# A change to a kernel

A Trainium2 kernel in raw Bass. Each change is traced through the code before it is run; then its result is given, and at the end why.

## The inputs

From the reference program:

~~~python
kernel_name = 'mk_gnn_resnorm_d4_gnn_r32_96f92c'
~~~

The reference program's inputs, by name, type and shape:

~~~text
x: float32 [50000, 128]
src: int32 [25000]
dst: int32 [25000]
edge_attr_128: float32 [25000, 128]
L0_gnn_W: float32 [128, 128]
L0_gnn_b: float32 [128]
L0_gnn_gamma: float32 [128]
L0_gnn_beta: float32 [128]
L1_gnn_weight: float32 [128, 128]
L1_gnn_bias: float32 [128]
L2_gnn_Wq: float32 [128, 128]
L2_gnn_bq: float32 [128]
L2_gnn_Wk: float32 [128, 128]
L2_gnn_bk: float32 [128]
L2_gnn_Wv: float32 [128, 128]
L2_gnn_bv: float32 [128]
L2_gnn_Wo: float32 [128, 128]
L2_gnn_bo: float32 [128]
L2_gnn_Wc: float32 [128, 8]
L2_gnn_bc: float32 [8]
L2_gnn_W1: float32 [128, 512]
L2_gnn_b1: float32 [512]
L2_gnn_W2: float32 [512, 128]
L2_gnn_b2: float32 [128]
L2_gnn_g1: float32 [128]
L2_gnn_be1: float32 [128]
L2_gnn_g2: float32 [128]
L2_gnn_be2: float32 [128]
L3_gnn_W: float32 [128, 128]
L3_gnn_b: float32 [128]
L3_gnn_alpha: float32 []
L3_gnn_gamma: float32 [128]
L3_gnn_beta: float32 [128]
~~~

## The kernel

This version passes the check below. Parts that the changes do not touch are left out, as marked.

~~~python
from contextlib import ExitStack
import concourse.bass as bass
from concourse import mybir
F32 = mybir.dt.float32
BF16 = mybir.dt.bfloat16
I32 = mybir.dt.int32
ALU = mybir.AluOpType
ACT = mybir.ActivationFunctionType
AX = mybir.AxisListType
P = 128
D = 128
N = 50000
E = 25000
NH = 8
HD = D // NH
T = 200
EP = T * P
TB = 100
GT = 4
EG = T // GT
NJ = 8
NG = N // (P * NJ)
TAILP = (N - NG * P * NJ) // NJ
NCOL = (NG + 1) * NJ
# ... lines 25 to 28 left out
def after(n, k=1):
# ... lines 30 to 35 left out
    def sb(self, stack, name, shape, dt=F32):
        return stack.enter_context(self.nc.sbuf_tensor(name, shape, dt))
    def ps(self, stack, name, shape, dt=F32):
        return stack.enter_context(self.nc.psum_tensor(name, shape, dt))
# ... lines 40 to 50 left out
        rows = k.sb(st, "ids_rows_i", [TB, 2, 2, P], I32)
# ... lines 52 to 62 left out
        stored = k.sem(st, "ids_stored")
# ... lines 64 to 158 left out
        table = [k.ps(st, f"cnt_table{a}", [P, 512]) for a in range(2)]
# ... lines 160 to 216 left out
def paced(eng, k, sem, value):
    eng.wait_ge(sem, value)
    eng.sem_inc(k.paces, 1)
def rank_phase(k):
    nc = k.nc
    with ExitStack() as st:
        row_b = k.sb(st, "rank_row_b", [P, 2, 2, GT * P])
# ... lines 224 to 234 left out
        rank = k.sb(st, "rank_rank", [P, 2 * GT], I32)
        load_s = k.sb(st, "rank_payload_slot", [P, 2 * GT, 4], I32)
        table = k.ps(st, "rank_table", [P, 512])
        look = [k.ps(st, f"rank_look{b}", [P, 2, 512]) for b in range(2)]
# ... lines 239 to 246 stand in the diff
            @block.sync
            def _(sp):
                with sp.Fori(0, EG // 2) as i:
                    for u in range(2):
                        g = i * 2 + u
                        sp.wait_ge(s["row_free"], after(g))
# ... lines 253 to 257 left out
            def _(pool):
                nc.gpsimd.iota(eid[:, :], pattern=[[P, T]], base=0, channel_multiplier=1).then_inc(s["numbered"], 1)
                with pool.Fori(0, EG // 2) as i:
                    for u in range(2):
                        paced(pool, k, s["ranked"], after(i * 2 + u, GT))
                        for j in range(GT):
                            q = u * GT + j
                            nc.gpsimd.indirect_dma_start(
# ... lines 266 to 272 stand in the diff
                dve.wait_ge(s["numbered"], 1)
                nc.vector.memset(load4[:, :, 3], 0)
                nc.vector.tensor_copy(load4[:, :, 2], eid[:, :])
                for a in range(2):
                    nc.vector.tensor_copy(load4[:, :, a], k.id_col[:, 0, a, :]).then_inc(s["filled"], 1)
                dve.wait_ge(s["filled"], 2)
                dve.sem_inc(s["row_free"], 2)
# ... lines 280 to 301 left out
                        dve.sem_inc(s["row_free"], 1)
# ... lines 303 to 365 left out
        same = k.sb(st, tag + "_same", [P, T])
# ... lines 367 to 440 left out
def segment_sum_phase(k, order, table, width, index, dest, tag, weigh, project=None, bias=None):
    nc = k.nc
    with ExitStack() as st:
        rows = k.sb(st, tag + "_rows", [P, 2, GT, width])
        index_s = k.sb(st, tag + "_index", [P, 2, GT], I32)
        last_s = k.sb(st, tag + "_last", [P, 2, GT], I32)
        row_b = k.sb(st, tag + "_row_b", [P, 2, GT, P])
        same = k.sb(st, tag + "_same", [P, 2, GT, P])
        cross = k.sb(st, tag + "_cross", [P, 2, GT, P])
        vals = k.sb(st, tag + "_vals", [P, 2, GT, D]) if weigh else rows
        sums = k.sb(st, tag + "_sums", [P, 2, GT, D])
        acc = [k.ps(st, f"{tag}_acc{j}", [P, 512]) for j in range(GT)]
        if project is not None:
            turned_sb = k.sb(st, tag + "_turned_sb", [P, 2, GT, P])
            sent = k.sb(st, tag + "_sent", [P, 2, GT, D])
            pt = [k.ps(st, f"{tag}_pt{u}", [P, GT, P]) for u in range(2)]
            pp = [k.ps(st, f"{tag}_pp{u}", [P, GT, D]) for u in range(2)]
        else:
            sent = sums
        names = ["index", "rows_free", "row_ready0", "row_ready1", "row_free", "masks", "masks_free",
# ... lines 461 to 469 stand in the diff
            @block.sync
            def _(sp):
                with sp.Fori(0, EG // 2) as i:
                    for u in range(2):
                        g = i * 2 + u
                        sp.wait_ge(s["row_free"], after(g))
# ... lines 476 to 479 left out
            def _(pool):
                pool.sem_inc(s["sent_free"], 2)
                with pool.Fori(0, EG // 2) as i:
                    for u in range(2):
# ... lines 484 to 490 left out
                        for j in range(GT):
                            nc.gpsimd.indirect_dma_start(
                                out=rows[:, u, j, :], out_offset=None, in_=table,
                                in_offset=bass.IndirectOffsetOnAxis(ap=index_s[:, u, j:j + 1], axis=0))\
                                .then_inc(s[f"got{u}"], 16)
                    for u in range(2):
                        paced(pool, k, s["project_copied" if project is not None else "copied"],
                              after(i * 2 + u) if project is not None else after(i * 2 + u, GT) + 1)
                        for j in range(GT):
                            nc.gpsimd.indirect_dma_start(
                                out=dest, out_offset=bass.IndirectOffsetOnAxis(ap=last_s[:, u, j:j + 1], axis=0),
# ... lines 502 to 508 stand in the diff
                nc.vector.memset(sums[:, 1, GT - 1, :], 0.0).then_inc(s["start"], 1)
                dve.wait_ge(s["start"], 1)
                dve.sem_inc(s["row_free"], 2)
                if weigh:
                    dve.sem_inc(s["rows_free"], 2)
                with dve.Fori(0, EG // 2) as i:
                    for u in range(2):
# ... lines 516 to 518 left out
                        cols = [c[:, bass.ds(g * GT, GT)].unsqueeze(2).broadcast_to([P, GT, P])
                                for c in (order.id_col, order.prev_col)]
                        nc.vector.tensor_tensor(same[:, u, :, :], row_b[:, u, :, :], cols[0], ALU.is_equal)
                        nc.vector.tensor_tensor(cross[:, u, :, :], row_b[:, u, :, :], cols[1],
# ... lines 523 to 529 stand in the diff
                            dve.sem_inc(s["rows_free"], 1)
            @block.scalar
            def _(act):
                act.sem_inc(s["copied"], 1)
                with act.Fori(0, EG // 2) as i:
                    for u in range(2):
                        g = i * 2 + u
                        for j in range(GT):
                            if j == 0:
                                act.wait_ge(s["sent_free"], after(g))
# ... lines 540 to 550 left out
            def _(pe):
# ... lines 552 to 555 left out
                with pe.Fori(0, EG // 2) as i:
                    for u in range(2):
                        g = i * 2 + u
                        pe.wait_ge(s["masks"], after(g))
# ... lines 560 to 566 stand in the diff
                            before = sums[:, u, j - 1, :] if j else sums[:, 1 - u, GT - 1, :]
                            pe.wait_ge(s["copied"], g * GT + j + 1)
                            mm = nc.tensor.matmul(acc[j][:, 0:D], cross[:, u, j, :], before, start=False, stop=True)
                            mm.then_inc(s["summed"], 1)
                        pe.wait_ge(s["summed"], after(g, GT))
# ... lines 572 to 574 left out
                        if project is not None:
                            pe.wait_ge(s["copied"], after(g, GT) + 1)
# ... lines 577 to 588 left out
        stored = k.sem(st, "zero_stored")
# ... lines 590 to 601 left out
    def __init__(self, id_row, id_col, prev_col, last_idx, payload=None, eid=None, cap_own=None, cap_far=None,
                 last_cap=None):
        self.id_row, self.id_col, self.prev_col, self.last_idx = id_row, id_col, prev_col, last_idx
        self.payload, self.eid, self.cap_own, self.cap_far, self.last_cap = payload, eid, cap_own, cap_far, last_cap
class Chain:
    def __init__(self, eng, sem, steps):
        self.eng, self.sem, self.steps = eng, sem, steps
    def begin(self, n):
        self.n, self.count = n, 0
    def link(self, ins):
        self.count += 1
        ins.then_inc(self.sem, 1)
# ... lines 614 to 627 stand in the diff
        for m in (most, most + 1):
# ... lines 629 to 635 stand in the diff
    return table[at, :].rearrange("(p j) d -> p j d", p=p)
class Linear:
    def __init__(self, k, st, tag, weight, bias=None, cols=NJ, out=None, spare=None):
        self.k, self.weight, self.bias, self.cols = k, weight, bias, cols
# ... lines 640 to 644 left out
        self.copied = k.sem(st, tag + "_copied")
        self.made = k.sem(st, tag + "_made")
        self.free = k.sem(st, tag + "_free")
# ... lines 648 to 674 left out
    def __init__(self, k, st, tag, cols=NJ, eps=EPS, factor=1.0, slots=2):
# ... lines 676 to 737 left out
        self.free = k.sem(st, tag + "_free")
# ... lines 739 to 743 left out
    def load(self, sp, n, i, u, p):
        sp.wait_ge(self.free, n + 1)
        sp.dma_start(self.x[0:p, u, :, :], node_rows(self.k.x, n, p)).then_inc(self.ready[u], 16)
        sp.dma_start(self.agg[0:p, u, :, :], node_rows(self.k.agg, n, p)).then_inc(self.ready[u], 16)
# ... lines 748 to 775 left out
        acc = k.ps(st, "mom_acc", [P, 512])
# ... lines 777 to 842 left out
                pe.sem_inc(s["summed"], 1)
# ... lines 844 to 857 left out
        got = k.sem(st, "const_got")
# ... lines 859 to 912 left out
                def store(what, c, rows):
                    def stage(n, i, u, p):
                        sp.wait_ge(s["normed" if c == 0 else "scaled"], n + 1)
                        sp.dma_start(node_rows(k.layer1, n, p, 2 * D)[:, :, c * D:(c + 1) * D], rows[0:p, u, :, :])\
                          .then_inc(s[f"{what}_stored{u}"], 16)
                    return stage
# ... lines 919 to 932 left out
                dve.sem_inc(s["reduced"], 1)
# ... lines 934 to 948 left out
                def reduce(n, i, u, p):
                    dve.wait_ge(s["squared"], n + 1)
                    nc.vector.tensor_reduce(length[0:p, u, 0, :],
                                            square[0:p, :, :].rearrange("p j (h d) -> p (j h) d", h=NH), AX.X,
                                            ALU.add).then_inc(s["reduced"], 1)
# ... lines 954 to 1015 left out
        ends = k.sb(st, "rs_ends", [P, 2, T])
# ... lines 1017 to 1068 left out
def exchange_phase(k, tag):
    nc = k.nc
    with ExitStack() as st:
        part = k.sb(st, tag + "_part", [TB, 2, 2, D])
        total = k.sb(st, tag + "_total", [TB, 2, 2, D])
        ps = [k.ps(st, f"{tag}_ps{a}", [P, 2, D]) for a in range(2)]
        s = {x: k.sem(st, f"{tag}_{x}") for x in ("got", "made", "out", "put")}
        with nc.Block() as block:
# ... lines 1077 to 1093 left out
            def _(pe):
                pe.wait_ge(s["got"], 64)
                for a in range(2):
                    for out in range(2):
                        for b in range(2):
                            last = nc.tensor.matmul(ps[a][0:TB, out, :], k.handed[:, a, b, out * TB:(out + 1) * TB],
# ... lines 1100 to 1349 stand in the diff
CE = CT * P
Q = NH * CH
# ... lines 1352 to 1359 left out
        ps = k.ps(st, "aw_ps", [P, 512])
# ... lines 1361 to 1385 left out
def scores_phase(k, o):
    nc = k.nc
    C = 2 * GT
    with ExitStack() as st:
        rows = k.sb(st, "sc_rows", [P, 2, C, 2 * D])
        index_s = k.sb(st, "sc_index", [P, 2, 2, GT], I32)
# ... lines 1392 to 1398 left out
        terms = k.sb(st, "sc_terms", [P, GT, D])
        dots = k.sb(st, "sc_dots", [P, GT, NH])
# ... lines 1401 to 1404 left out
        names = ["index", "free", "attr0", "attr1", "attr_tail", "attr_free", "added", "normed", "turned", "copied",
# ... lines 1406 to 1413 stand in the diff
            @block.sync
            def _(sp):
                edge_attr = k.a["edge_attr_128"]
                def put(g, i, u):
# ... lines 1418 to 1445 left out
            def _(pool):
                with pool.Fori(0, EG // 2) as i:
                    for u in range(2):
# ... lines 1449 to 1453 left out
                        for c in range(2):
                            for j in range(GT):
                                nc.gpsimd.indirect_dma_start(
                                    out=rows[:, u, c * GT + j, :], out_offset=None, in_=k.layer1,
                                    in_offset=bass.IndirectOffsetOnAxis(ap=index_s[:, u, c, j:j + 1], axis=0))\
                                    .then_inc(k.gathered[u], 16)
            @block.vector
            def _(dve):
                norm.prepare(dve)
                nc.vector.memset(attr[:, :, :, :], 0.0).then_inc(s["cleared"], 1)
                dve.wait_ge(s["cleared"], 1)
# ... lines 1465 to 1471 stand in the diff
                    dve.sem_inc(s["free"], 1)
# ... lines 1473 to 1475 left out
                def score(g, i, u):
                    dve.wait_ge(s["query"], g + 1)
                    nc.vector.tensor_tensor(terms[:, :, :], query[:, :, :], out_ps[1][:, :, :],
                                            ALU.mult).then_inc(s["product"], 1)
                    dve.wait_ge(s["product"], g + 1)
# ... lines 1481 to 1498 left out
                def values(g, i, u):
                    act.wait_ge(s["made"], g + 2)
                    act.wait_ge(s["scored"], g + 1)
                    nc.scalar.activation(query[:, :, :], out_ps[0][:, :, :], ACT.Copy).then_inc(s["query"], 1)
                    act.wait_ge(s["value_free"], g + 1)
                    nc.scalar.activation(value[:, u, :, :], out_ps[2][:, :, :], ACT.Copy).then_inc(s["value"], 1)
                act.sem_inc(s["copied"], 1)
# ... lines 1506 to 1553 left out
        def sb(name, shape, dt=F32):
            return k.sb(st, "sm_" + name, shape, dt)
# ... lines 1556 to 1560 left out
        score = sb("score", [Q, CE])
        p = sb("p", [Q, CE])
        run = sb("run", [Q, 2, CE])
# ... lines 1564 to 1569 left out
        end_ps = k.ps(st, "sm_end_ps", [P, 512])
# ... lines 1571 to 1602 left out
                    v.tensor_copy(score[:, kt * P:(kt + 1) * P], t_ps[0:Q, kt % 4, :]).then_inc(s["copied"], 1)
# ... lines 1604 to 1698 left out
                    nc.tensor.transpose(end_ps[0:1, 0:Q], col[:, 0:1], k.ident[0:Q, 0:Q]).then_inc(s["ends"], 1)
# ... lines 1700 to 1711 left out
        rows = k.sb(st, "fill_rows", [P, NJ, D])
        load_constants(k, [(rows[:, j, :], row.partition_broadcast(P)) for j in range(NJ)])
        stored = k.sem(st, "fill_stored")
# ... lines 1715 to 1727 left out
        def sb(name, shape):
            return k.sb(st, "tf_" + name, shape)
# ... lines 1730 to 1732 left out
        both = sb("both", [P, 2, NJ, 2 * D])
# ... lines 1734 to 1756 left out
                def load(n, i, u, p):
                    sp.wait_ge(s["free"], n + 1)
                    sp.dma_start(both[0:p, u, :, :], node_rows(k.layer1, n, p, 2 * D)).then_inc(s[f"ready{u}"], 16)
# ... lines 1760 to 1762 left out
                def store(n, i, u, p):
                    sp.wait_ge(s["x3_made"], n + 3)
                    sp.dma_start(node_rows(k.x3, n, p), x3[0:p, u, :, :]).then_inc(s[f"stored{u}"], 16)
# ... lines 1766 to 1777 left out
                def freed(n, i, u, p):
                    pool.wait_ge(s["added"], n + 1)
                    pool.sem_inc(s["free"], 1)
# ... lines 1781 to 1789 left out
                pool.sem_inc(s["free"], 2)
# ... lines 1791 to 1892 left out
def mean_layer_phase(k, out):
    nc = k.nc
    a = k.a
    with ExitStack() as st:
        def sb(name, shape):
            return k.sb(st, "ml_" + name, shape)
# ... lines 1899 to 1937 left out
                def load(n, i, u, p):
                    sp.wait_ge(s["free"], n + 1)
                    sp.wait_ge(s["shifted"], n + 1)
                    sp.dma_start(x3[0:p, u, :, :], node_rows(k.x3, n, p)).then_inc(s[f"ready{u}"], 16)
                    sp.dma_start(agg[0:p, u, :, :], node_rows(k.agg, n, p)).then_inc(s[f"ready{u}"], 16)
                def store(n, i, u, p):
                    sp.wait_ge(s["res_made"], n + 3)
                    sp.dma_start(node_rows(out, n, p), res[0:p, u, :, :]).then_inc(s[f"stored{u}"], 16)
# ... lines 1946 to 1973 left out
                dve.sem_inc(s["free"], 2)
# ... lines 1975 to 1989 left out
                    dve.sem_inc(s["free"], 1)
# ... lines 1991 to 2021 left out
        clear_semaphores(nc, [x for norm in norms for x in norm.sems] + conv.sems + list(s.values()))
ROUTING_STEPS = 4
def build(nc, a, out):
    k = Ctx(nc, None)
    k.a = a
# ... lines 2027 to 2033 stand in the diff
        k.dst_row = nc.dram_tensor("dst_row", (EP + 1,), F32, kind="Internal").ap()
        k.low_row = nc.dram_tensor("low_row", (EP,), F32, kind="Internal").ap()
        k.sorted4 = nc.dram_tensor("sorted4", (EP, 4), I32, kind="Internal").ap()
# ... lines 2037 to 2040 left out
        k.pairs = nc.dram_tensor("pairs", (EP, 2 * D), F32, kind="Internal").ap()
        k.end_sums = nc.dram_tensor("end_sums", (2, T, D), F32, kind="Internal").ap()
        k.handed_sums = nc.dram_tensor("handed_sums", (2, T, D), F32, kind="Internal").ap()
        k.values = nc.dram_tensor("values", (EP, D + NH), F32, kind="Internal").ap()
# ... lines 2045 to 2047 left out
        k.qkv_b = k.sb(st, "qkv_b", [1, 3, D])
        k.wc = k.sb(st, "wc", [P, NH])
# ... lines 2050 to 2056 stand in the diff
        k.ones3 = k.sb(st, "ones3", [3, P], BF16)
        k.zeros = k.sb(st, "zeros", [P, NJ * D])
# ... lines 2059 to 2063 left out
        k.before = k.sb(st, "before", [P, P])
        k.earlier = k.sb(st, "earlier", [P, P])
        k.last_part = k.sb(st, "last_part", [P, 1])
        k.id_col = k.sb(st, "id_col", [P, 1, 2, T])
# ... lines 2068 to 2093 left out
        with ExitStack() as routing:
            k.vals = k.sb(routing, "vals", [P, T, D])
            k.end_mask = k.sb(routing, "end_mask", [P, T, 2])
            k.ends2 = k.sb(routing, "ends2", [2, T])
            k.handed = k.sb(routing, "handed", [TB, 2, 2, T])
            routing_setup_phase(k, by_src)
            for step in range(ROUTING_STEPS + 1):
# ... lines 2101 to 2106 stand in the diff
        fill_phase(k, k.msum, a["L2_gnn_bo"])
        def by_head(dve, out, rows, g):
            return nc.vector.tensor_tensor(
                out.rearrange("p t (h d) -> p t h d", h=NH), rows[:, :, 0:D].rearrange("p t (h d) -> p t h d", h=NH),
                rows[:, :, D:D + NH].unsqueeze(3).broadcast_to([P, GT, NH, HD]), ALU.mult)
# ... lines 2112 to 2134 left out
~~~

## The check

Each version is built for the chip and then run in the instruction-level simulator with its race detector on. The run must end, and the outputs must be finite and agree with the reference within bounds. A version can fail by a data race, a semaphore race, a deadlock, NaN or inf, wrong values, a read of memory that it has not written, or a refusal by the build. The simulator fills memory that was never written with NaN and refuses most reads of bytes that still belong to an earlier tile.

## Change 1, to the kernel above

~~~diff
--- before.py
+++ after.py
@@ -239,8 +239,8 @@
         names = ["numbered", "filled", "row_ready0", "row_ready1", "row_free", "hot", "marked", "copied", "added",
                  "looked", "look_free", "ids", "twins", "picks", "ranked", "slot_free0", "slot_free1"]
         s = {x: k.sem(st, "rank_" + x) for x in names}
-        out0 = k.scatter_count
-        k.scatter_count += (EG // 2) * 16 * GT
+        out0 = list(k.scatter_base)
+        k.scatter_base = [x + (EG // 2) * 16 * GT for x in k.scatter_base]
         sems = list(s.values())
         s.update(sent0=k.scattered[0], sent1=k.scattered[1])
         with nc.Block() as block:
@@ -266,7 +266,7 @@
                                 out=k.sorted4[:, :], out_offset=bass.IndirectOffsetOnAxis(ap=rank[:, q:q + 1], axis=0),
                                 in_=load_s[:, q, :], in_offset=None).then_inc(s[f"sent{u}"], 16)
                     for u in range(2):
-                        pool.wait_ge(s[f"sent{u}"], i * (16 * GT) + (out0 + 16 * GT))
+                        pool.wait_ge(s[f"sent{u}"], i * (16 * GT) + (out0[u] + 16 * GT))
                         pool.sem_inc(s[f"slot_free{u}"], 1)
             @block.vector
             def _(dve):
@@ -461,9 +461,9 @@
                  "weighed", "summed", "copied", "sent_free", "start", "turned", "turned_copied",
                  "projected", "project_copied", "picked"]
         s = {x: k.sem(st, f"{tag}_{x}") for x in names}
-        in0, out0 = k.gather_count, k.scatter_count
-        k.gather_count += (EG // 2) * 16 * GT
-        k.scatter_count += (EG // 2) * 16 * GT
+        in0, out0 = list(k.gather_base), list(k.scatter_base)
+        k.gather_base = [x + (EG // 2) * 16 * GT for x in k.gather_base]
+        k.scatter_base = [x + (EG // 2) * 16 * GT for x in k.scatter_base]
         sems = list(s.values())
         s.update(got0=k.gathered[0], got1=k.gathered[1], put0=k.scattered[0], put1=k.scattered[1])
         with nc.Block() as block:
@@ -502,7 +502,7 @@
                                 in_=sent[:, u, j, :], in_offset=None, bounds_check=N - 1, oob_is_err=False)\
                                 .then_inc(s[f"put{u}"], 16)
                     for u in range(2):
-                        pool.wait_ge(s[f"put{u}"], i * (16 * GT) + (out0 + 16 * GT))
+                        pool.wait_ge(s[f"put{u}"], i * (16 * GT) + (out0[u] + 16 * GT))
                         pool.sem_inc(s["sent_free"], 1)
             @block.vector
             def _(dve):
@@ -523,7 +523,7 @@
                                                 ALU.is_equal).then_inc(s["masks"], 1)
                         dve.wait_ge(s["masks"], after(g))
                         dve.sem_inc(s["row_free"], 1)
-                        dve.wait_ge(s[f"got{u}"], i * (16 * GT) + (in0 + 16 * GT))
+                        dve.wait_ge(s[f"got{u}"], i * (16 * GT) + (in0[u] + 16 * GT))
                         if weigh:
                             weigh(dve, vals[:, u, :, :], rows[:, u, :, :], g).then_inc(s["weighed"], 1)
                             dve.wait_ge(s["weighed"], after(g))
@@ -560,7 +560,7 @@
                         if weigh:
                             pe.wait_ge(s["weighed"], after(g))
                         else:
-                            pe.wait_ge(s[f"got{u}"], i * (16 * GT) + (in0 + 16 * GT))
+                            pe.wait_ge(s[f"got{u}"], i * (16 * GT) + (in0[u] + 16 * GT))
                         for j in range(GT):
                             nc.tensor.matmul(acc[j][:, 0:D], same[:, u, j, :], vals[:, u, j, :], start=True,
                                              stop=False)
@@ -614,14 +614,14 @@
         self.eng.wait_ge(self.sem, self.n * self.steps + self.count)
     def end(self):
         assert self.count == self.steps
-def staggered(eng, *stages):
+def staggered(eng, *stages, full=NG, tail=TAILP):
     most = max(lag for _, lag in stages)
     def static(m):
         for stage, lag in stages:
             n = m - lag
-            if 0 <= n <= NG:
-                stage(n, n // 2, n % 2, TAILP if n == NG else P)
-    pairs = (NG - most) // 2
+            if 0 <= n < full or (n == full and tail):
+                stage(n, n // 2, n % 2, tail if n == full else P)
+    pairs = (full - most) // 2
     for m in range(most):
         static(m)
     with eng.Fori(0, pairs) as i:
@@ -629,7 +629,7 @@
             for stage, lag in stages:
                 n = m - lag
                 stage(i * 2 + n, i + n // 2, n % 2, P)
-    for m in range(most + 2 * pairs, NG + 1 + most):
+    for m in range(most + 2 * pairs, full + 1 + most):
         static(m)
 def node_rows(table, n, p, width=D):
     at = slice(n * P * NJ, n * P * NJ + p * NJ) if isinstance(n, int) else bass.ds(n * (P * NJ), P * NJ)
@@ -1100,250 +1100,262 @@
                                                     part[:, 1 - a, b, :], start=(b == 0), stop=(b == 1))
                 last.then_inc(s["made"], 1)
         clear_semaphores(nc, list(s.values()))
+RT = 2 * GT
+RU = T // RT
 def routing_phase(k, o, step, last_step, tag):
     nc = k.nc
     first, last = step == 0, step == last_step
-    F = GT * D
+    F = RT * D
     with ExitStack() as st:
         def sb(name, shape, dt=F32):
             return k.sb(st, f"{tag}_{name}", shape, dt)
-        if not last:
-            pair = sb("pair", [P, 2, GT, 2, D])
         if first:
-            own = sb("own", [P, 2, GT, D])
-            index_s = sb("index", [P, 2, 2, GT], I32)
+            pair = sb("pair", [P, 2, RT, 2, D])
+            own = sb("own", [P, 2, RT, D])
+            index_s = sb("index", [P, 2, 2, RT], I32)
         else:
-            row_b = sb("row_b", [P, 2, GT, P])
-            same = sb("same", [P, 2, GT, P])
-            ends = sb("ends", [2, 2, GT, P])
-            handed = sb("handed", [2, 2, GT, D])
-            y_sb = sb("y", [P, 2, GT, D])
-            acc = [k.ps(st, f"{tag}_acc{u}", [P, GT, D]) for u in range(2)]
+            same = sb("same", [P, 2, RT, P])
+            ends = sb("ends", [2, 2, RT, P])
+            handed = sb("handed", [2, 2, RT, D])
+            y_sb = sb("y", [P, 2, RT, D])
+            acc = [k.ps(st, f"{tag}_acc{u}", [P, RT, D]) for u in range(2)]
         if last:
-            sent = sb("sent", [P, 2, GT, D])
-            last_s = sb("last", [P, 2, GT], I32)
+            sent = sb("sent", [P, 2, RT, D])
+            last_s = sb("last", [P, 2, RT], I32)
         else:
-            mask_s = sb("mask", [P, 2, GT, 2])
-            end_out = sb("end_out", [2, 2, GT, D])
-            end_ps = [k.ps(st, f"{tag}_end{u}", [P, GT, D]) for u in range(2)]
-            weight = sb("weight", [P, 2, GT * NH])
-        terms = sb("terms", [P, 2, 2, GT, D])
-        dots = sb("dots", [P, 2, 2, GT * NH])
-        logs = sb("logs", [P, 2, GT * NH])
-        inv = sb("inv", [P, 2, GT * NH])
-        score = sb("score", [P, 2, GT * NH])
-        names = ["index", "free", "rows0", "rows1", "row_free", "same", "ends",
-                 "summed", "acc_free", "copied", "squared", "product", "reduced", "log", "inverse", "scored",
-                 "weighed", "valued", "paired", "masked", "end_made", "end_copied", "end_put0", "end_put1", "end_free",
-                 "sent", "sent_free", "paired_put0", "paired_put1"]
+            if not first:
+                far = sb("far", [P, 2, RT, D])
+                both = sb("both", [P, 2, RT, D])
+            mask_s = sb("mask", [P, 2, RT, 2])
+            end_out = sb("end_out", [2, RT, D])
+            end_ps = [k.ps(st, f"{tag}_end{u}", [P, RT, D]) for u in range(2)]
+            weight = sb("weight", [P, 2, RT * NH])
+        terms = sb("terms", [P, 2, RT, D])
+        dots = sb("dots", [P, 2, 2, RT * NH])
+        logs = sb("logs", [P, 2, RT * NH])
+        inv = sb("inv", [P, 2, RT * NH])
+        score = sb("score", [P, 2, RT * NH])
+        names = ["index", "free", "rows0", "rows1", "far0", "far1", "both0", "both1", "row_free", "same", "ends",
+                 "summed", "copied", "squared", "product", "reduced", "log", "inverse", "scored", "masked",
+                 "weighed", "valued", "paired", "end_made", "end_copied", "end_put", "sent", "sent_free",
+                 "paired_put0", "paired_put1"]
         s = {x: k.sem(st, f"{tag}_{x}") for x in names}
-        in0, out0 = k.gather_count, k.scatter_count
-        k.gather_count += (EG // 2) * 32 * GT * first
-        k.scatter_count += (EG // 2) * 16 * GT * last
+        even, odd = (RU + 1) // 2, RU // 2
+        in0, out0 = list(k.gather_base), list(k.scatter_base)
+        for u, units in enumerate((even, odd)):
+            k.gather_base[u] += units * 32 * RT * first
+            k.scatter_base[u] += units * 16 * RT * last
         sems = list(s.values())
         s.update(own0=k.gathered[0], own1=k.gathered[1], put0=k.scattered[0], put1=k.scattered[1])
-        def tiles(column, g):
-            return column[:, bass.ds(g * GT, GT)]
-        def edge_rows(table, g, width):
-            return table[bass.ds(g * F, F), :].rearrange("(t p) c -> p t c", p=P)
+        def tiles(column, n):
+            return column[:, n * RT:n * RT + RT] if isinstance(n, int) else column[:, bass.ds(n * RT, RT)]
+        def rows_at(n, width):
+            return slice(n * width, n * width + width) if isinstance(n, int) else bass.ds(n * width, width)
+        def edge_rows(table, n):
+            return table[rows_at(n, F), :].rearrange("(t p) c -> p t c", p=P)
         def by_head(ap):
             return ap.rearrange("p t (h d) -> p t h d", h=NH)
         def per_head(ap):
-            return ap.rearrange("p (t h) -> p t h", h=NH).unsqueeze(3).broadcast_to([P, GT, NH, HD])
+            return ap.rearrange("p (t h) -> p t h", h=NH).unsqueeze(3).broadcast_to([P, RT, NH, HD])
+        def run(eng, *stages):
+            staggered(eng, *stages, full=RU, tail=None)
         with nc.Block() as block:
             @block.sync
             def _(sp):
-                def load(g, i, u):
-                    sp.wait_ge(s["row_free"], g + 1)
-                    sp.dma_start(row_b[:, u, :, :].rearrange("p t e -> p (t e)"),
-                                 o.id_row[bass.ds(g * F, F)].partition_broadcast(P)).then_inc(s[f"rows{u}"], 16)
-                    sp.dma_start(handed[:, u, :, :], k.handed_sums[:, bass.ds(g * GT, GT), :])\
+                def load_rows(n, i, u, p):
+                    sp.wait_ge(s["row_free"], n + 1)
+                    sp.dma_start(same[:, u, :, :].rearrange("p t e -> p (t e)"),
+                                 o.id_row[rows_at(n, F)].partition_broadcast(P)).then_inc(s[f"rows{u}"], 16)
+                    sp.dma_start(handed[:, u, :, :], k.handed_sums[:, rows_at(n, RT), :])\
                       .then_inc(s[f"rows{u}"], 16)
-                    if not last:
-                        sp.dma_start(pair[:, u, :, :, :].rearrange("p t c d -> p t (c d)"),
-                                     edge_rows(k.pairs, g, 2 * D)).then_inc(s[f"rows{u}"], 16)
-                def store(g, i, u):
-                    if first:
-                        sp.wait_ge(s["paired"], g + 1)
-                        sp.dma_start(edge_rows(k.pairs, g, 2 * D), pair[:, u, :, :, :]
-                                     .rearrange("p t c d -> p t (c d)")).then_inc(s[f"paired_put{u}"], 16)
-                    sp.wait_ge(s["end_copied"], g + 1)
-                    sp.dma_start(k.end_sums[:, bass.ds(g * GT, GT), :], end_out[:, u, :, :])\
-                      .then_inc(s[f"end_put{u}"], 16)
-                def stored(g, i, u):
-                    sp.wait_ge(s[f"end_put{u}"], i * 16 + 16)
-                    if first:
-                        sp.wait_ge(s[f"paired_put{u}"], i * 16 + 16)
-                    sp.sem_inc(s["end_free"], 1)
-                sp.sem_inc(s["end_free"], 2)
-                with sp.Fori(0, EG // 2) as i:
-                    for stage in ([] if first else [load]) + ([] if last else [store, stored]):
-                        for u in range(2):
-                            stage(i * 2 + u, i, u)
+                def load_far(n, i, u, p):
+                    sp.wait_ge(s["reduced"], n + 1)
+                    sp.dma_start(far[:, u, :, :], edge_rows(k.pairs, n)[:, :, 0:D]).then_inc(s[f"far{u}"], 16)
+                def load_both(n, i, u, p):
+                    sp.wait_ge(s["valued"], n + 1)
+                    sp.dma_start(both[:, u, :, :], edge_rows(k.pairs, n)[:, :, D:2 * D]).then_inc(s[f"both{u}"], 16)
+                def store_pair(n, i, u, p):
+                    sp.wait_ge(s["paired"], n + 1)
+                    sp.dma_start(edge_rows(k.pairs, n), pair[:, u, :, :, :].rearrange("p t c d -> p t (c d)"))\
+                      .then_inc(s[f"paired_put{u}"], 16)
+                def store_ends(n, i, u, p):
+                    sp.wait_ge(s["end_copied"], n + 1)
+                    sp.dma_start(k.end_sums[:, rows_at(n, RT), :], end_out[:, :, :]).then_inc(s["end_put"], 16)
+                if first:
+                    sp.sem_inc(s["end_put"], 16)
+                    run(sp, (store_pair, 1), (store_ends, 2))
+                    sp.wait_ge(s["paired_put0"], 16 * even)
+                    sp.wait_ge(s["paired_put1"], 16 * odd)
+                    sp.wait_ge(s["end_put"], 16 * RU + 16)
+                elif last:
+                    run(sp, (load_rows, 0))
+                else:
+                    sp.sem_inc(s["end_put"], 16)
+                    run(sp, (load_rows, 0), (load_far, 0), (load_both, 0), (store_ends, 5))
+                    sp.wait_ge(s["end_put"], 16 * RU + 16)
             @block.gpsimd
             def _(pool):
-                def gather(g, i, u):
-                    pool.wait_ge(s["free"], g + 1)
-                    pool.sem_inc(k.paces, 1)
-                    paced(pool, k, s["end_free"], g + 1)
-                    nc.gpsimd.tensor_copy(index_s[:, u, 0, :], tiles(o.cap_far, g))
-                    nc.gpsimd.tensor_copy(index_s[:, u, 1, :], tiles(o.cap_own, g)).then_inc(s["index"], 1)
-                    paced(pool, k, s["index"], g + 1)
-                    for j in range(GT):
+                def gather(n, i, u, p):
+                    paced(pool, k, s["free"], n + 1)
+                    nc.gpsimd.tensor_copy(index_s[:, u, 0, :], tiles(o.cap_far, n))
+                    nc.gpsimd.tensor_copy(index_s[:, u, 1, :], tiles(o.cap_own, n)).then_inc(s["index"], 1)
+                    paced(pool, k, s["index"], n + 1)
+                    for j in range(RT):
                         for c, out in ((0, pair[:, u, j, 0, :]), (1, own[:, u, j, :])):
                             nc.gpsimd.indirect_dma_start(
                                 out=out, out_offset=None, in_=k.layer1_halves,
                                 in_offset=bass.IndirectOffsetOnAxis(ap=index_s[:, u, c, j:j + 1], axis=0))\
                                 .then_inc(s[f"own{u}"], 16)
-                def values(g, i, u):
-                    paced(pool, k, s["weighed"], g + 1)
-                    nc.gpsimd.tensor_tensor(
-                        by_head(k.vals[:, bass.ds(g * GT, GT), :]), by_head(pair[:, u, :, 1, :]),
-                        per_head(weight[:, u, :]), ALU.mult)\
-                        .then_inc(s["valued"], 1)
-                    paced(pool, k, s["end_made"], g + 1)
-                    nc.gpsimd.tensor_copy(mask_s[:, u, :, :], tiles(k.end_mask, g)).then_inc(s["masked"], 1)
-                    paced(pool, k, s["valued"], g + 1)
-                    if not first:
-                        pool.sem_inc(s["row_free"], 1)
-                def scatter(g, i, u):
-                    paced(pool, k, s["sent"], g + 1)
-                    nc.gpsimd.tensor_copy(last_s[:, u, :], tiles(o.last_cap, g)).then_inc(s["index"], 1)
-                    paced(pool, k, s["index"], g + 1)
-                    for j in range(GT):
+                def values(n, i, u, p):
+                    paced(pool, k, s["weighed"], n + 1)
+                    paced(pool, k, s[f"both{u}"], i * 16 + 16)
+                    nc.gpsimd.tensor_tensor(by_head(tiles(k.vals, n)), by_head(both[:, u, :, :]),
+                                            per_head(weight[:, u, :]), ALU.mult).then_inc(s["valued"], 1)
+                    paced(pool, k, s["end_made"], n + 1)
+                    nc.gpsimd.tensor_copy(mask_s[:, u, :, :], tiles(k.end_mask, n)).then_inc(s["masked"], 1)
+                def scatter(n, i, u, p):
+                    paced(pool, k, s["sent"], n + 3)
+                    nc.gpsimd.tensor_copy(last_s[:, u, :], tiles(o.last_cap, n)).then_inc(s["index"], 1)
+                    paced(pool, k, s["index"], n + 1)
+                    for j in range(RT):
                         nc.gpsimd.indirect_dma_start(
                             out=k.layer1_halves,
                             out_offset=bass.IndirectOffsetOnAxis(ap=last_s[:, u, j:j + 1], axis=0),
                             in_=sent[:, u, j, :], in_offset=None, bounds_check=2 * N - 1, oob_is_err=False)\
                             .then_inc(s[f"put{u}"], 16)
-                def scattered(g, i, u):
-                    pool.wait_ge(s[f"put{u}"], i * (16 * GT) + (out0 + 16 * GT))
+                def scattered(n, i, u, p):
+                    pool.wait_ge(s[f"put{u}"], i * (16 * RT) + (out0[u] + 16 * RT))
                     pool.sem_inc(s["sent_free"], 1)
-                if not first and not last:
-                    pool.sem_inc(s["row_free"], 2)
-                if last:
+                if first:
+                    run(pool, (gather, 0))
+                elif last:
                     pool.sem_inc(s["sent_free"], 2)
-                with pool.Fori(0, EG // 2) as i:
-                    for stage in ([gather] if first else []) + ([scatter, scattered] if last else [values]):
-                        for u in range(2):
-                            stage(i * 2 + u, i, u)
+                    run(pool, (scatter, 0), (scattered, 1))
+                else:
+                    pool.sem_inc(s["valued"], 2)
+                    run(pool, (values, 0))
             @block.vector
             def _(dve):
-                rows = 32 if last else 48
-                def equal(g, i, u):
-                    dve.wait_ge(s[f"rows{u}"], i * rows + rows)
-                    dve.wait_ge(s["summed"], g + 1)
-                    nc.vector.tensor_tensor(same[:, u, :, :], row_b[:, u, :, :],
-                                            tiles(o.id_col, g).unsqueeze(2).broadcast_to([P, GT, P]),
+                def equal(n, i, u, p):
+                    dve.wait_ge(s[f"rows{u}"], i * 32 + 32)
+                    nc.vector.tensor_tensor(ends[:, u, :, :], same[0:2, u, :, :],
+                                            tiles(k.ends2, n).unsqueeze(2).broadcast_to([2, RT, P]),
+                                            ALU.is_equal).then_inc(s["ends"], 1)
+                    dve.wait_ge(s["ends"], n + 1)
+                    nc.vector.tensor_tensor(same[:, u, :, :], same[:, u, :, :],
+                                            tiles(o.id_col, n).unsqueeze(2).broadcast_to([P, RT, P]),
                                             ALU.is_equal).then_inc(s["same"], 1)
-                    nc.vector.tensor_tensor(ends[:, u, :, :], row_b[0:2, u, :, :],
-                                            tiles(k.ends2, g).unsqueeze(2).broadcast_to([2, GT, P]),
-                                            ALU.is_equal).then_inc(s["ends"], 1)
-                def pairs(g, i, u):
-                    dve.wait_ge(s[f"own{u}"], i * (32 * GT) + (in0 + 32 * GT))
+                def pairs(n, i, u, p):
+                    dve.wait_ge(s[f"own{u}"], i * (32 * RT) + (in0[u] + 32 * RT))
                     nc.vector.tensor_tensor(pair[:, u, :, 1, :], pair[:, u, :, 0, :], own[:, u, :, :],
                                             ALU.add).then_inc(s["paired"], 1)
-                def reduce(g, i, u):
+                def reduce(n, i, u, p):
                     if not last:
                         if not first:
-                            dve.wait_ge(s["copied"], g + 1)
-                        left = own[:, u, :, :] if first else y_sb[:, u, :, :]
-                        nc.vector.tensor_tensor(terms[:, u, 0, :, :], left, pair[:, u, :, 0, :],
+                            dve.wait_ge(s["copied"], n + 3)
+                            dve.wait_ge(s["reduced"], n + 2)
+                            dve.wait_ge(s[f"far{u}"], i * 16 + 16)
+                        nc.vector.tensor_tensor(terms[:, 0, :, :], own[:, u, :, :] if first else y_sb[:, u, :, :],
+                                                pair[:, u, :, 0, :] if first else far[:, u, :, :],
                                                 ALU.mult).then_inc(s["product"], 1)
-                        dve.wait_ge(s["product"], g + 1)
+                        dve.wait_ge(s["product"], n + 1)
                     lo, hi = (0, 1) if first else (1, 2) if last else (0, 2)
                     if not first:
-                        dve.wait_ge(s["squared"], g + 1)
+                        dve.wait_ge(s["squared"], n + 1)
                     nc.vector.tensor_reduce(dots[:, u, lo:hi, :],
-                                            terms[:, u, lo:hi, :, :].rearrange("p c t (h d) -> p (c t h) d", h=NH),
+                                            terms[:, lo:hi, :, :].rearrange("p c t (h d) -> p (c t h) d", h=NH),
                                             AX.X, ALU.add).then_inc(s["reduced"], 1)
-                def scored(g, i, u):
-                    if first:
-                        return
-                    dve.wait_ge(s["inverse"], g + 1)
+                def scored(n, i, u, p):
+                    dve.wait_ge(s["inverse"], n + 1)
                     if last:
-                        dve.wait_ge(s["sent_free"], g + 1)
+                        dve.wait_ge(s["sent_free"], n + 1)
                         nc.vector.tensor_tensor(by_head(sent[:, u, :, :]), by_head(y_sb[:, u, :, :]),
-                                                per_head(inv[:, u, :]),
-                                                ALU.mult).then_inc(s["sent"], 1)
-                        dve.wait_ge(s["sent"], g + 1)
-                        dve.sem_inc(s["row_free"], 1)
+                                                per_head(inv[:, u, :]), ALU.mult).then_inc(s["sent"], 1)
                     else:
                         nc.vector.tensor_tensor(score[:, u, :], dots[:, u, 0, :], inv[:, u, :],
                                                 ALU.mult).then_inc(s["scored"], 1)
-                def freed(g, i, u):
-                    if first:
-                        dve.wait_ge(s["valued"], g + 1)
-                        dve.sem_inc(s["free"], 1)
-                if last:
-                    dve.sem_inc(s["row_free"], 2)
+                def first_values(n, i, u, p):
+                    dve.wait_ge(s["end_made"], n + 1)
+                    nc.vector.tensor_copy(mask_s[:, u, :, :], tiles(k.end_mask, n)).then_inc(s["masked"], 1)
+                    dve.wait_ge(s["weighed"], n + 1)
+                    nc.vector.tensor_tensor(by_head(tiles(k.vals, n)), by_head(pair[:, u, :, 1, :]),
+                                            per_head(weight[:, u, :]), ALU.mult).then_inc(s["valued"], 1)
+                    dve.wait_ge(s["valued"], n + 3)
+                    dve.wait_ge(s[f"paired_put{u}"], i * 16 + 16)
+                    dve.sem_inc(s["free"], 1)
                 if first:
                     dve.sem_inc(s["free"], 2)
-                with dve.Fori(0, EG // 2) as i:
-                    for stage in ([pairs] if first else [equal]) + [reduce, scored, freed]:
-                        for u in range(2):
-                            stage(i * 2 + u, i, u)
+                    dve.sem_inc(s["valued"], 2)
+                    run(dve, (pairs, 0), (reduce, 0), (first_values, 0))
+                else:
+                    dve.sem_inc(s["reduced"], 2)
+                    if last:
+                        dve.sem_inc(s["sent"], 2)
+                    run(dve, (scored, 2), (equal, 0), (reduce, 1))
             @block.scalar
             def _(act):
-                def squares(g, i, u):
-                    if first:
-                        return
-                    act.wait_ge(s["summed"], g + 3)
+                def squares(n, i, u, p):
+                    act.wait_ge(s["summed"], n + 1)
+                    if last:
+                        act.wait_ge(s["sent"], n + 1)
                     nc.scalar.activation(y_sb[:, u, :, :], acc[u][:, :, :], ACT.Copy).then_inc(s["copied"], 1)
-                    act.wait_ge(s["copied"], g + 1)
-                    nc.scalar.activation(terms[:, u, 1, :, :], y_sb[:, u, :, :], ACT.Square).then_inc(s["squared"], 1)
-                def inverse(g, i, u):
-                    if first:
-                        return
-                    act.wait_ge(s["reduced"], g + 1)
+                    act.wait_ge(s["copied"], n + 3)
+                    act.wait_ge(s["reduced"], n + 2)
+                    nc.scalar.activation(terms[:, 1, :, :], y_sb[:, u, :, :], ACT.Square).then_inc(s["squared"], 1)
+                def inverse(n, i, u, p):
+                    act.wait_ge(s["reduced"], n + 3)
                     nc.scalar.activation(logs[:, u, :], dots[:, u, 1, :], ACT.Ln).then_inc(s["log"], 1)
-                    act.wait_ge(s["log"], g + 1)
+                    act.wait_ge(s["log"], n + 1)
                     nc.scalar.activation(inv[:, u, :], logs[:, u, :], ACT.Exp, scale=-0.5).then_inc(s["inverse"], 1)
-                def weigh(g, i, u):
-                    if last:
-                        return
-                    act.wait_ge(s["reduced" if first else "scored"], g + 1)
+                def weigh(n, i, u, p):
+                    act.wait_ge(s["reduced" if first else "scored"], n + 1)
                     nc.scalar.activation(weight[:, u, :], dots[:, u, 0, :] if first else score[:, u, :],
                                          ACT.Exp).then_inc(s["weighed"], 1)
-                def copy_ends(g, i, u):
-                    if last:
-                        return
-                    act.wait_ge(s["end_made"], g + 3)
-                    act.wait_ge(s["end_free"], g + 1)
-                    nc.scalar.activation(end_out[:, u, :, :], end_ps[u][0:2, :, :], ACT.Copy)\
+                def copy_ends(n, i, u, p):
+                    act.wait_ge(s["end_made"], n + 3)
+                    act.wait_ge(s["end_put"], n * 16 + 16)
+                    nc.scalar.activation(end_out[:, :, :], end_ps[u][0:2, :, :], ACT.Copy)\
                         .then_inc(s["end_copied"], 1)
-                with act.Fori(0, EG // 2) as i:
-                    for stage in (squares, inverse, weigh, copy_ends):
-                        for u in range(2):
-                            stage(i * 2 + u, i, u)
+                if not first:
+                    act.sem_inc(s["copied"], 2)
+                if first:
+                    run(act, (weigh, 0), (copy_ends, 1))
+                elif last:
+                    run(act, (squares, 0), (inverse, 0))
+                else:
+                    run(act, (squares, 1), (weigh, 2), (copy_ends, 3), (inverse, 1))
             @block.tensor
             def _(pe):
-                def sums(g, i, u):
-                    if first:
-                        return
-                    pe.wait_ge(s["same"], g + 1)
-                    pe.wait_ge(s["ends"], g + 1)
-                    for j in range(GT):
-                        nc.tensor.matmul(acc[u][:, j, :], same[:, u, j, :], k.vals[:, bass.ds(g * GT + j, 1), :],
+                def sums(n, i, u, p):
+                    pe.wait_ge(s["same"], n + 1)
+                    pe.wait_ge(s["copied"], n + 1)
+                    for j in range(RT):
+                        nc.tensor.matmul(acc[u][:, j, :], same[:, u, j, :], k.vals[:, rows_at_tile(n, j), :],
                                          start=True, stop=False)
                         mm = nc.tensor.matmul(acc[u][:, j, :], ends[:, u, j, :], handed[:, u, j, :], start=False,
                                               stop=True)
                     mm.then_inc(s["summed"], 1)
-                def end_sums(g, i, u):
-                    if last:
-                        return
-                    pe.wait_ge(s["valued"], g + 1)
-                    paced(pe, k, s["masked"], g + 1)
-                    for j in range(GT):
-                        mm = nc.tensor.matmul(end_ps[u][0:2, j, :], mask_s[:, u, j, :],
-                                              k.vals[:, bass.ds(g * GT + j, 1), :], start=True, stop=True)
+                    pe.wait_ge(s["summed"], n + 1)
+                    pe.sem_inc(s["row_free"], 1)
+                def end_sums(n, i, u, p):
+                    pe.wait_ge(s["valued"], n + 3)
+                    paced(pe, k, s["masked"], n + 1)
+                    for j in range(RT):
+                        mm = nc.tensor.matmul(end_ps[u][0:2, j, :], mask_s[:, u, j, :], k.vals[:, rows_at_tile(n, j), :],
+                                              start=True, stop=True)
                     mm.then_inc(s["end_made"], 1)
-                pe.sem_inc(s["summed"], 2)
-                pe.sem_inc(s["end_made"], 2)
-                with pe.Fori(0, EG // 2) as i:
-                    for stage in (sums, end_sums):
-                        for u in range(2):
-                            stage(i * 2 + u, i, u)
+                def rows_at_tile(n, j):
+                    return slice(n * RT + j, n * RT + j + 1) if isinstance(n, int) else bass.ds(n * RT + j, 1)
+                if not last:
+                    pe.sem_inc(s["end_made"], 2)
+                if not first:
+                    pe.sem_inc(s["row_free"], 2)
+                if first:
+                    run(pe, (end_sums, 0))
+                elif last:
+                    run(pe, (sums, 0))
+                else:
+                    run(pe, (sums, 0), (end_sums, 3))
         clear_semaphores(nc, sems)
 CH = 8
 CT = T // CH
@@ -1406,8 +1418,8 @@
                  "made", "query", "value", "value_put0", "value_put1", "value_free", "product", "dots", "scored",
                  "emptied", "cleared"]
         s = {x: k.sem(st, "sc_" + x) for x in names}
-        in0 = k.gather_count
-        k.gather_count += (EG // 2) * 32 * GT
+        in0 = list(k.gather_base)
+        k.gather_base = [x + (EG // 2) * 32 * GT for x in k.gather_base]
         full = E // (GT * P)
         assert full % 2 == 0 and full + 2 == EG
         with nc.Block() as block:
@@ -1465,7 +1477,7 @@
                 dve.sem_inc(s["free"], 2)
                 dve.sem_inc(s["scored"], 1)
                 def add(g, i, u):
-                    dve.wait_ge(k.gathered[u], i * (32 * GT) + (in0 + 32 * GT))
+                    dve.wait_ge(k.gathered[u], i * (32 * GT) + (in0[u] + 32 * GT))
                     nc.vector.tensor_tensor(xin[:, u, :, :], rows[:, u, :, 0:D], rows[:, u, :, D:2 * D],
                                             ALU.add).then_inc(s["added"], 1)
                     dve.wait_ge(s["added"], g + 1)
@@ -2027,7 +2039,7 @@
     k.x, k.src, k.dst = a["x"], a["src"], a["dst"]
     with ExitStack() as st:
         k.paces = k.sem(st, "paces")
-        k.gather_count = k.scatter_count = 0
+        k.gather_base, k.scatter_base = [0, 0], [0, 0]
         k.gathered = [k.sem(st, f"gathered{u}") for u in range(2)]
         k.scattered = [k.sem(st, f"scattered{u}") for u in range(2)]
         k.src_row = nc.dram_tensor("src_row", (EP + 1,), F32, kind="Internal").ap()
@@ -2050,7 +2062,6 @@
         k.bc = k.sb(st, "bc", [1, NH])
         k.wo = k.sb(st, "wo", [P, D])
         k.bo_row = k.sb(st, "bo_row", [1, D])
-        k.scores = k.sb(st, "scores", [P, T, NH])
         k.gcn_w = k.sb(st, "gcn_w", [P, D])
         k.gcn_c = k.sb(st, "gcn_c", [P, D])
         k.ones = k.sb(st, "ones", [P, P])
@@ -2101,6 +2112,7 @@
                 if step:
                     exchange_phase(k, f"ex{step}")
                 routing_phase(k, by_src, step, ROUTING_STEPS, f"ro{step}")
+        k.scores = k.sb(st, "scores", [P, T, NH])
         attention_weights_phase(k)
         scores_phase(k, by_dst)
         softmax_phase(k, by_dst)
~~~

### Trace

1. The diff, in order.
- `rank_phase`, `segment_sum_phase`, `scores_phase`: `gather_count`/`scatter_count` become per-slot lists; waits use `in0[u]`, `out0[u]`.
- `staggered`: gains `full` and `tail`; defaults `NG`, `TAILP`.
- `routing_phase`: units grow from 4 to 8 tiles (`RT = 8`, `RU = 25`). `row_b` goes (rows land in `same`), `pair` remains only in the first step, and `far`, `both` are added. `terms` and `end_out` become single-buffered. `acc`, `end_ps` double in size. The loops run through `run`, and `end_free` gives way to `end_put`, which starts at 16.
- `k.scores` moves behind the routing scope.

2. Base lists. `EG // 2` = 25. A rank slot receives 25 × 4 × 16 = 1600, which is what the base gains. In routing, slot 0 has `even` = 13 units and slot 1 has 12. The first step issues 8 × 2 gathers of 16 per unit = 256 = `32 * RT`. `in0 = list(k.gather_base)` is a copy taken before `k.gather_base[u] +=`, so the captured base stays put. Slot 0's last unit, i = 12, waits for base + 12·256 + 256 = 13·256, the full count. Closed.

3. `staggered`. For defaults, NG = 48 and TAILP = (50000 − 49152)/8 = 106, which is truthy, so n = 48 still runs with 106. With `full=25, tail=None`, n = 25 is dropped. For most = 5: static m = 0..4, pairs = 10, loop m = 5..24, static m = 25..30. A lag-5 stage gets n = 0..24 and a lag-0 stage n = 0..24. Each unit runs once. Closed.

4. PSUM. `[P, 8, 128]` in fp32 is 4096 bytes, two banks. Two `acc` and two `end_ps` take 8 banks, exactly the 8 that the Trainium skill's PSUM page gives. Each matmul writes 128 columns inside one bank, four j per bank. Groups are opened and closed one j at a time, so no open partial sum is cleared by another's `start=True`. Closed.

5. SBUF in a middle step, per partition: `same`, `ends`, `handed`, `y`, `far`, `both`, `terms` at 8192 each = 57344; `end_out` 4096; the small ones 3200 (mask 128, weight 512, dots 1024, logs, inv, score 512 each). `k.vals` is 102400. The other persistent tensors are partly left out, so the total cannot be formed. Moving `k.scores` gives back 6400 bytes during routing, and no printed line reads it there.

6. First step, does it run? DVE runs pairs, reduce, first_values of unit n. `reduce` 0 makes `reduced` 1, `weigh` 0 makes `weighed` 1, and `valued` goes 2 → 3, which meets `n + 3`. It then waits for `paired_put0` ≥ 16. SP issues `store_pair` 0 at m = 1, waiting only for `paired` ≥ 1. ACT's `copy_ends` 0 runs at m = 1, after `weigh` 1, with `end_put` = 16 already there. `weigh` 1 needs DVE's unit 1, which follows `store_pair` 0. `copy_ends` 1 at m = 2 needs `end_put` ≥ 32, from `store_ends` 0 at SP m = 2. Before that stands `store_pair` 1, needing `paired` ≥ 2, met. It closes on those waits.
Is the single `terms` half overwritten under its reader? `first_values` waits for `weighed`, which follows `reduced`, before the next unit's multiply. Closed.

7. A middle step (step 1 is neither first nor last). Per-engine orders at trip m:
- SP: `load_rows` m, `load_far` m, `load_both` m, `store_ends` m−5.
- Pool: `values` m (its own lag 0).
- DVE: `scored` m−2, `equal` m, `reduce` m−1.
- ACT: `squares` m−1, `weigh` m−2, `copy_ends` m−3, `inverse` m−1.
- PE: `sums` m, `end_sums` m−3.
Initial values: `row_free` 2, `reduced` 2, `valued` 2, `copied` 2, `end_made` 2, `end_put` 16.

8. Does the score chain itself move? `sums` 0 needs `same` 1; `squares` 0 at ACT m = 1 needs `summed` 1 and `reduced` ≥ 2, met. `reduce` 0 at DVE m = 1 brings `reduced` to 3, and `inverse` 0 waits for 3. `scored` 0 at DVE m = 2 waits for `inverse` 1, and `weigh` 0 at ACT m = 2 waits for `scored` 1. The chain advances. `load_both` 2 waits for `valued` ≥ 3, thus `values` 0, thus `weigh` 0, which comes in ACT trip 2. That is reachable, as `squares` 1 in front of it needs only rows 1.

9. Does the single `end_out` fit the lags? ACT: `act.wait_ge(s["end_put"], n * 16 + 16)`. For `copy_ends` 0 (ACT m = 3) the value 16 is there. For `copy_ends` 1 (ACT m = 4) the wait is for 32, and the only further increment is the DMA of `store_ends` 0. `(store_ends, 5)` places that at SP m = 5, behind `load_rows` 5, `load_far` 5 and `load_both` 5.

10. `load_both` 5: `sp.wait_ge(s["valued"], n + 1)` asks for 6. The start is 2 (`pool.sem_inc(s["valued"], 2)`), and each `values` adds 1, so `values` 0..3 must complete. `values` 3 begins with `paced(pool, k, s["weighed"], n + 1)`, asking for 4. `weighed` starts at 0 and only `weigh` increments it, so `weigh` 3 is needed. With lag 2 that is ACT trip m = 5.

11. ACT at that moment is in trip 4, whose order is `squares` 3, `weigh` 2, `copy_ends` 1, `inverse` 3. It has done `weigh` 0, 1, 2, so `weighed` = 3 and `valued` reaches at most 5. `copy_ends` 1 blocks ACT on `end_put` ≥ 32. SP blocks on `valued` ≥ 6 ahead of the store that would raise `end_put`. The cycle is: `copy_ends` 1 → `store_ends` 0 → `load_both` 5 → `values` 3 → `weigh` 3 → `copy_ends` 1.

12. Could another increment break it? `run(sp, ...)` keeps the stage order within a trip, so SP cannot pass a blocked wait. The final `sp.wait_ge(s["end_put"], ...)` adds nothing, and the initial `sp.sem_inc(s["end_put"], 16)` is already counted. The static prologue covers SP m = 0..4, where n = m − 5 is negative and no store is made. ACT has most = 3, so its loop's first trip pair is m = 3, 4, giving `copy_ends` 0 and 1 as used above. No timing alters the cycle.

13. Remaining places. The last step has no end sums: SP has only `load_rows`, ACT `squares` then `inverse`. `scored` 0 brings `sent` to 3, meeting the scatter's `n + 3`. The first step stores with lag 2 and has no load ahead of the store that depends on `weigh`, so it lacks this cycle. In `equal`, `same` is overwritten in place, but the `ends` compare is waited for first. Mixing `sem_inc` and a DMA on `end_put` departs from the advice on the Trainium skill's DMA page that a DMA's semaphore be 0 at first use. The counts still separate each store, because `store_ends` n+1 needs `end_copied` n+2.

14. Weighing. Counts, PSUM and the first routing step close. A space refusal cannot be decided from the printed tensors. The cycle in the first middle step is certain on every schedule and precedes any output, so the forecast is a deadlock in step 1 of the routing.

Verdict before the run: it deadlocks (chance of passing: 4 in 100).

### Result

The version deadlocked.

~~~text
DeadlockException: Deadlock detected!
simulate(): machine quiescent with 11 timeline(s) still parked — deadlock:
  Core 0: ACT waits for SP, SP waits for PL, PL waits for ACT.
  The program has branches, so an instruction said to be still to come may never run.
  Core 0: ACT is stuck at I-4158 (Activation, kernel.py:1317): ro1_end_put (Sem127) is 16 and must be >= 32. SP I-3845 (DMACopy, kernel.py:1183) would add 16, but comes 4 instructions after I-12688, where SP is stuck; 6 more instructions would add to it.
  Core 0: SP is stuck at I-12688 (FusedRegOps, just before kernel.py:1176): ro1_valued (Sem131) is 5 and must be >= 6. PL I-3916 (TensorTensor, kernel.py:1212) adds 1 on each pass of its loop, and PL is stuck in that loop at I-3937; 2 more instructions would add to it.
  Core 0: PL is stuck at I-3937 (EventSemaphore, just before kernel.py:1212): ro1_weighed (Sem132) is 3 and must be >= 4. ACT I-4129 (Activation, ker
~~~

## Trying a fix

Steps 9 to 11 found it: ACT in `copy_ends` 1 wants `ro1_end_put` 32 and has 16; SP in `load_both` 5 wants `ro1_valued` 6 and has 5; PL in `values` 3 wants `ro1_weighed` 4 and has 3. `store_ends` 0 must precede `load_both` 5. The message is cut after PL.

~~~diff
--- before.py
+++ after.py
@@ -1192,5 +1192,5 @@
                 else:
                     sp.sem_inc(s["end_put"], 16)
-                    run(sp, (load_rows, 0), (load_far, 0), (load_both, 0), (store_ends, 5))
+                    run(sp, (load_rows, 0), (load_far, 0), (load_both, 0), (store_ends, 4))
                     sp.wait_ge(s["end_put"], 16 * RU + 16)
             @block.gpsimd
~~~

With lag 4, `store_ends` k follows `load_both` k+4, which needs only `weigh` k+2; ACT issues that ahead of `copy_ends` k+1. The store itself needs `copy_ends` k, from ACT's previous trip, so the circle opens. SP now has 10 pairs from m = 4 and a tail through m = 29, which still stores units 0 to 24. The space and the counts stay as they were. A race or wrong value behind the deadlock, in later steps, is the remaining risk. Chance of passing: 83 in 100.

The patched version passed the check.

The run confirms that the deadlock is gone and that no race, wrong value or space refusal lay behind it; the patched version was not run on a chip. The patch cures the cycle and keeps the change. `load_rows` k+5 and `load_far` k+5 now stand behind `store_ends` k as well. "needs only `weigh` k+2" is false: `values` k+2 also waits for its `both{u}` load and follows `values` k+1.

## Why change 1 failed

The deciding rule comes from the code: each engine meets its waits in program order, so a single-slot `end_out` needs `store_ends` n issued before any load that waits, through other engines, on work behind `copy_ends` n+1.

Before the change `end_out` had two slots and `end_free` started at 2. SP stored unit g in the same trip as its load, ahead of `load` g+2.

A chip running the failing version's waits would hang too, since the Trainium skill's page on debugging hangs names unsatisfiable semaphore waits as a cause; not run.

The trace in hindsight. The forecast of the trace was right. Steps 9 to 11 decided it, and they hold.

Step 8 is false where it says "`squares` 1 in front of it needs only rows 1": `squares` 1 also waits for `reduced` >= 3, thus `reduce` 0, and its Square for `copied` >= 4. `reduce` 0 comes in DVE trip 1, so the chain still moves.

Step 5 left the space total open because persistent tensors are left out; the program reached the simulator, so the build did not refuse it. Step 13's doubt about presetting `end_put` also stands in the patched version, where the check accepted it; no chip run tested that departure from the advice that the semaphore be 0 at first use.

To carry over. When a staged loop gives a buffer fewer slots, check for each stage that leads to a slot being freed which waits stand ahead of it on its engine, and follow them through the other engines at the chosen lags back to the stage that needs the slot freed.
